# Reordering of the prologue work on the Pool, Scalar, Vector and Tensor queues, with a new split of the weight residuals between Pool and Vector

A Trainium2 kernel in raw Bass, reviewed for correctness before it was run.

## The reference

~~~python
import numpy as np
import jax
import jax.numpy as jnp
def _softmax(x, axis=-1):
    return jax.nn.softmax(x, axis=axis)
def _gelu(x):
    return jax.nn.gelu(x, approximate=True)
def _silu(x):
    return jax.nn.silu(x)
def _sigmoid(x):
    return jax.nn.sigmoid(x)
def _layernorm(x, axis=-1, eps=1e-05):
    m = jnp.mean(x, axis=axis, keepdims=True)
    v = jnp.var(x, axis=axis, keepdims=True)
    return (x - m) / jnp.sqrt(v + eps)
def _scatter_add(tgt, idx, src, axis=0):
    return tgt.at[idx].add(src)
def _segment_sum(src, seg, n):
    return jax.ops.segment_sum(src, seg, n)
kernel_name = 'mk_xattn_ffn_d1_seqx_r4_3669d0'
def setup_inputs(seed: int=0):
    np.random.seed(seed)
    _w = jnp.asarray
    def _rec_inputs():
        import jax
        import jax.numpy as jnp
        _rk = jax.random.key(seed)
        x = -0.000125 + 0.9999 * jax.random.normal(jax.random.fold_in(_rk, 1), (2, 512, 1024), jnp.float32)
        _lenS = 512 - jax.random.randint(jax.random.fold_in(_rk, 7), (2,), 0, max(1, 512 // 4) + 1, jnp.int32)
        _lenS2 = 1024 - jax.random.randint(jax.random.fold_in(_rk, 8), (2,), 0, max(1, 1024 // 4) + 1, jnp.int32)
        _ctx_4096P = jax.random.normal(jax.random.fold_in(_rk, 11), (2, 16, 1024), jnp.float32)
        _ctx_4096c = jax.random.dirichlet(jax.random.fold_in(_rk, 511), 0.3 * jnp.ones((16,), jnp.float32), (2, 1024))
        _ctx_4096t = jnp.einsum('bsk,bkd->bsd', _ctx_4096c, _ctx_4096P)
        _ctx_4096t = _ctx_4096t * jax.lax.rsqrt(jnp.mean(jnp.square(_ctx_4096t)) + 1e-12) * 0.953939
        ctx_4096 = -5.72187e-05 + 0.999849 * (_ctx_4096t + 0.3 * jax.random.normal(jax.random.fold_in(_rk, 611), (2, 1024, 1024), jnp.float32))
        return (x, ctx_4096)
    x, ctx_4096 = _rec_inputs()
    def _L0_xattn_setup():
        import jax, jax.numpy as jnp
        import numpy as np
        QMIN = 0.0
        QMAX = 255.0
        def fake_quant(x, scale, zp):
            s = scale.reshape(())
            z = zp.reshape(())
            q = jnp.clip(jnp.round(x / s + z), QMIN, QMAX)
            return (q - z) * s
        key = jax.random.key(seed)
        k1, k2 = jax.random.split(key)
        B, M, K, N = (4, 512, 1024, 1024)
        x1 = jax.random.normal(k1, (B, M, K), dtype=jnp.float32)
        x2 = jax.random.normal(k2, (B, K, N), dtype=jnp.float32)
        x1_scale = jnp.full((1,), 8.0 / 255.0, dtype=jnp.float32)
        x1_zp = jnp.full((1,), 128.0, dtype=jnp.float32)
        x2_scale = jnp.full((1,), 8.0 / 255.0, dtype=jnp.float32)
        x2_zp = jnp.full((1,), 128.0, dtype=jnp.float32)
        return {'x1': x1, 'x2': x2, 'x1_scale': x1_scale, 'x1_zp': x1_zp, 'x2_scale': x2_scale, 'x2_zp': x2_zp}
    _L0_xattn_all = _L0_xattn_setup()
    _L0_xattn_in = {k: v for k, v in _L0_xattn_all.items() if k in ('x1_scale', 'x1_zp', 'x2_scale', 'x2_zp')}
    del _L0_xattn_all
    def _L0_ffn_setup():
        import jax, jax.numpy as jnp
        import numpy as np
        D_IN = 1024
        D_OUT = 1024
        RANK = 16
        NUM_EXPERTS = 8
        TOP_K = 2
        SCALING = 32.0 / RANK
        key = jax.random.key(seed)
        ks = jax.random.split(key, 6)
        x = jax.random.normal(ks[0], (4, 512, D_IN), dtype=jnp.float32)
        W_base = jax.random.normal(ks[1], (D_OUT, D_IN), dtype=jnp.float32) * (1.0 / np.sqrt(D_IN))
        b_base = jax.random.normal(ks[2], (D_OUT,), dtype=jnp.float32) * 0.01
        W_router = jax.random.normal(ks[3], (NUM_EXPERTS, D_IN), dtype=jnp.float32) * 0.01
        A_stack = jax.random.uniform(ks[4], (NUM_EXPERTS, RANK, D_IN), dtype=jnp.float32, minval=-1.0, maxval=1.0) * (1.0 / np.sqrt(D_IN))
        B_stack = jax.random.normal(ks[5], (NUM_EXPERTS, D_OUT, RANK), dtype=jnp.float32) * 0.02
        return {'x': x, 'W_base': W_base, 'b_base': b_base, 'W_router': W_router, 'A_stack': A_stack, 'B_stack': B_stack}
    _L0_ffn_all = _L0_ffn_setup()
    _L0_ffn_in = {k: v for k, v in _L0_ffn_all.items() if k in ('W_base', 'b_base', 'W_router', 'A_stack', 'B_stack')}
    del _L0_ffn_all
    return {'x': x, 'ctx_4096': ctx_4096, 'L0_xattn_x1_scale': _L0_xattn_in['x1_scale'], 'L0_xattn_x1_zp': _L0_xattn_in['x1_zp'], 'L0_xattn_x2_scale': _L0_xattn_in['x2_scale'], 'L0_xattn_x2_zp': _L0_xattn_in['x2_zp'], 'L0_ffn_W_base': _L0_ffn_in['W_base'], 'L0_ffn_b_base': _L0_ffn_in['b_base'], 'L0_ffn_W_router': _L0_ffn_in['W_router'], 'L0_ffn_A_stack': _L0_ffn_in['A_stack'], 'L0_ffn_B_stack': _L0_ffn_in['B_stack']}
def reference(x, ctx_4096, L0_xattn_x1_scale, L0_xattn_x1_zp, L0_xattn_x2_scale, L0_xattn_x2_zp, L0_ffn_W_base, L0_ffn_b_base, L0_ffn_W_router, L0_ffn_A_stack, L0_ffn_B_stack):
    import jax
    import jax.numpy as jnp
    def _L0_xattn_ref(x1, x2, x1_scale, x1_zp, x2_scale, x2_zp):
        import jax, jax.numpy as jnp
        import numpy as np
        QMIN = 0.0
        QMAX = 255.0
        def fake_quant(x, scale, zp):
            s = scale.reshape(())
            z = zp.reshape(())
            q = jnp.clip(jnp.round(x / s + z), QMIN, QMAX)
            return (q - z) * s
        q1 = fake_quant(x1, x1_scale, x1_zp)
        q2 = fake_quant(x2, x2_scale, x2_zp)
        return jnp.matmul(q1, q2)
    def _L0_ffn_ref(x, W_base, b_base, W_router, A_stack, B_stack):
        import jax, jax.numpy as jnp
        import numpy as np
        D_IN = 1024
        D_OUT = 1024
        RANK = 16
        NUM_EXPERTS = 8
        TOP_K = 2
        SCALING = 32.0 / RANK
        orig_shape = x.shape
        xf = x.reshape(-1, D_IN)
        logits = xf @ W_router.T
        probs = jax.nn.softmax(logits, axis=-1)
        topk_p, topk_i = jax.lax.top_k(probs, TOP_K)
        topk_p = topk_p / jnp.sum(topk_p, axis=-1, keepdims=True)
        combine = jnp.sum(jax.nn.one_hot(topk_i, NUM_EXPERTS, dtype=xf.dtype) * topk_p[..., None], axis=1)
        h = jnp.einsum('nd,erd->ner', xf, A_stack)
        h = h * combine[..., None]
        lora_out = jnp.einsum('ner,eor->no', h, B_stack) * SCALING
        base_out = xf @ W_base.T + b_base
        out = base_out + lora_out
        return out.reshape(orig_shape[:-1] + (D_OUT,))
    x = x + _L0_xattn_ref(_layernorm(x, axis=-1), ctx_4096, L0_xattn_x1_scale, L0_xattn_x1_zp, L0_xattn_x2_scale, L0_xattn_x2_zp)
    x = x + _L0_ffn_ref(_layernorm(x, axis=-1), L0_ffn_W_base, L0_ffn_b_base, L0_ffn_W_router, L0_ffn_A_stack, L0_ffn_B_stack)
    return x
_drawn_inputs = setup_inputs
def setup_inputs(seed=0):
    import zlib
    import numpy as np
    out = dict(_drawn_inputs(seed))
    spreads = {}
    factors = {'L0_ffn_b_base': 64.0,
     'L0_ffn_W_router': 8.0,
     'L0_ffn_A_stack': 8.0,
     'L0_ffn_B_stack': 8.0}
    for name, (base, spread) in spreads.items():
        noise = np.random.default_rng([zlib.crc32(name.encode()), seed]).standard_normal(out[name].shape)
        drawn = base * np.exp(spread * noise) if base else spread * noise
        out[name] = jnp.asarray(drawn.astype(out[name].dtype))
    for name, factor in factors.items():
        out[name] = (out[name] * factor).astype(out[name].dtype)
    return out
~~~

## The kernel before

This version passed the check below.

~~~python
from contextlib import ExitStack
import concourse.bass as bass
from concourse import mybir
P = 128
ALU = mybir.AluOpType
ACT = mybir.ActivationFunctionType
F32 = mybir.dt.float32
F32R = mybir.dt.float32r
F16 = mybir.dt.float16
BF16 = mybir.dt.bfloat16
U8 = mybir.dt.uint8
I32 = mybir.dt.int32
U32 = mybir.dt.uint32
CENTRE = 128.0
EPS = 1e-5
Y_SCALE = 1024.0
AR_FLOOR = 1e-30
EXPONENT = 0x7F800000
RSQRT_SEED = float(0x5F3759DF)
SCALING = 2.0
def xattn_ffn(nc, x, ctx_kv, quant, w_t, bias, ar_t, b_t, out):
    B, S, D = x.shape
    T = B * S // P
    TB = T // B
    K = D // P
    ER = b_t.shape[0]
    EX = 8
    RANK = ER // EX
    AR = ar_t.shape[1] // K
    H = 512
    NH = D // H
    RING = 6
    PAIRS = T // 2
    PPB = TB // 2
    assert ER == P and AR == ER + EX and NH == 2 and D == ctx_kv.shape[1]
    x_tiles = x.rearrange("b (t p) d -> (b t) p d", p=P)
    out_tiles = out.rearrange("b (t p) d -> (b t) p d", p=P)
    ctx_tiles = ctx_kv.rearrange("b (k p) n -> (b k) p n", p=P)
    w_tiles = w_t.rearrange("(k p) n -> k p n", p=P)
    with ExitStack() as stack:
        def sb(name, shape, dt):
            return stack.enter_context(nc.sbuf_tensor(name, shape, dt))
        def sem(name):
            return stack.enter_context(nc.semaphore(name))
        xs = sb("xs", [P, T, D], F32)
        stage = sb("stage", [P, RING, D], F32)
        ctx_u8 = sb("ctx_u8", [P, 3, D], U8)
        a2 = sb("a2", [P, K, D], BF16)
        x_u8 = sb("x_u8", [P, 2, D], U8)
        a1 = sb("a1", [P, 2, D], BF16)
        a1_t = sb("a1_t", [P, 4, K, P], BF16)
        corr = sb("corr", [P, B, D], F32)
        bias_sb = sb("bias_sb", [P, D], F32)
        w_hi = sb("w_hi", [P, K, D], F32R)
        w_lo = sb("w_lo", [P, K, D], F32R)
        ar_hi = sb("ar_hi", [P, K, AR], F16)
        ar_lo = sb("ar_lo", [P, K, AR], F16)
        b_hi = sb("b_hi", [P, D], F32R)
        b_lo = sb("b_lo", [P, D], F32R)
        y = sb("y", [P, K * AR], F32)
        yt_hi = sb("yt_hi", [P, 2, K, P], F32R)
        yt_lo = sb("yt_lo", [P, 2, K, P], F32R)
        yt_hi16 = sb("yt_hi16", [P, K, P], F16)
        yt_lo16 = sb("yt_lo16", [P, K, P], F16)
        hc = sb("hc", [P, ER], F32)
        hct_hi = sb("hct_hi", [P, P], F32R)
        hct_lo = sb("hct_lo", [P, P], F32R)
        ident = sb("ident", [P, P], F32)
        ident16 = sb("ident16", [P, P], BF16)
        ones16 = sb("ones16", [P, P], BF16)
        expert_i = sb("expert_i", [P, ER], I32)
        expert = sb("expert", [P, ER], F32)
        prm = sb("prm", [P, 4], F32)
        inv_s = sb("inv_s", [P, 4], F32)
        con = sb("con", [P, 8], F32)
        bn = sb("bn", [P, 2, 2, 6], F32)
        mv = sb("mv", [P, 2, 2], F32)
        rsq = sb("rsq", [P, 6, 2], F32)
        peak = sb("peak", [P, 2], F32)
        peak_all = sb("peak_all", [P, 2], F32)
        ar_scale = sb("ar_scale", [P, 2], F32)
        ar_undo = sb("ar_undo", [P, 2], F32)
        q_scale = sb("q_scale", [P, T], F32)
        q_bias = sb("q_bias", [P, T], F32)
        rowsum = sb("rowsum", [P, T], F32)
        row_term = sb("row_term", [P, T], F32)
        y_scale = sb("y_scale", [P, 2], F32)
        y_bias = sb("y_bias", [P, 2], F32)
        wait_pad = sb("wait_pad", [P, 1], F32)
        top = sb("top", [P, 8], F32)
        top_i = sb("top_i", [P, 8], U32)
        top_f = sb("top_f", [P, 8], F32)
        gate = sb("gate", [P, 8], F32)
        c1 = sb("c1", [P, ER], F32)
        c2 = sb("c2", [P, ER], F32)
        cw = sb("cw", [P, ER], F32)
        ps = stack.enter_context(nc.psum_tensor("ps", [P, 8, H], F32))
        s12, d1, d2, col_scale, row_scale, k_d1, den_scale = (con[:, i:i + 1] for i in range(7))
        def s1_bank(t):
            return 4 * (t // 2 % 2) + 2 * (t % 2)
        def a1_bank(t):
            return 4 * (t // 2 % 2) + t % 2
        COLSUM_BANKS = slice(6, 8)
        COLSUM_FROM = 4
        OUT_BANK = [0, 4]
        AR_BANK = 2
        HCT = slice(256, 256 + P)
        def yt_banks(t):
            return slice(2, 4) if t == 0 else slice(6, 8)
        quant_in = sem("quant_in")
        x_in = [sem(f"x_in{t}") for t in range(T)]
        stage_in = [sem(f"stage_in{r}") for r in range(RING)]
        ar_in, b_in, bias_in = sem("ar_in"), sem("b_in"), sem("bias_in")
        stored = sem("stored")
        ident_ready, iota_ready = sem("ident_ready"), sem("iota_ready")
        ident16_ready, ones_ready = sem("ident16_ready"), sem("ones_ready")
        consts_ready = sem("consts_ready")
        vec_step = sem("vec_step")
        x_statistics = sem("x_statistics")
        q_scaled = sem("q_scaled")
        x_quantised = sem("x_quantised")
        x_centred = sem("x_centred")
        a1_transposed = sem("a1_transposed")
        a1t_ready = sem("a1t_ready")
        ctx_quantised = sem("ctx_quantised")
        ctx_centred = sem("ctx_centred")
        a2_used = sem("a2_used")
        stage1_done = sem("stage1_done")
        summed = sem("summed")
        colsum_done = sem("colsum_done")
        corr_ready = sem("corr_ready")
        x1_ready = sem("x1_ready")
        row_ready = sem("row_ready")
        w_hi_ready = sem("w_hi_ready")
        w_lo_ready = [sem(f"w_lo_ready{k}") for k in range(K)]
        peak_ready, peak_all_ready, ar_scaled = sem("peak_ready"), sem("peak_all_ready"), sem("ar_scaled")
        ar_hi_ready, ar_lo_ready = sem("ar_hi_ready"), sem("ar_lo_ready")
        b_hi_ready, b_lo_ready = sem("b_hi_ready"), sem("b_lo_ready")
        ln_step = sem("ln_step")
        y_scaled = sem("y_scaled")
        y_ready = sem("y_ready")
        y_transposed = sem("y_transposed")
        yt_hi_ready, yt_lo_ready = sem("yt_hi_ready"), sem("yt_lo_ready")
        yt_hi16_ready, yt_lo16_ready = sem("yt_hi16_ready"), sem("yt_lo16_ready")
        ar_done = sem("ar_done")
        gate_step = sem("gate_step")
        gate_diff = sem("gate_diff")
        gate_exp = sem("gate_exp")
        hc_ready = sem("hc_ready")
        hc_transposed = sem("hc_transposed")
        hct_hi_ready, hct_lo_ready = sem("hct_hi_ready"), sem("hct_lo_ready")
        out_done = sem("out_done")
        bias_added = sem("bias_added")
        def staged(n):
            return stage_in[n % RING], 16 * (n // RING + 1)
        block = stack.enter_context(nc.Block())
        @block.sync
        def _(sp):
            def load_x(t):
                sp.dma_start(xs[:, t, :], x_tiles[t]).then_inc(x_in[t], 16)
            def load_staged(n):
                if n >= RING:
                    m = n - RING
                    if m < B * K:
                        sp.wait_ge(ctx_quantised, m + 1)
                    else:
                        sp.wait_ge(w_hi_ready, m - B * K + 1)
                        sp.wait_ge(w_lo_ready[m - B * K], 1)
                src = ctx_tiles[n] if n < B * K else w_tiles[n - B * K]
                sp.dma_start(stage[:, n % RING, :], src).then_inc(stage_in[n % RING], 16)
            sp.dma_start(prm[:, :], quant.partition_broadcast(P)).then_inc(quant_in, 16)
            load_x(0)
            load_x(1)
            for n in range(4):
                load_staged(n)
            load_x(2)
            load_x(3)
            for n in range(4, K):
                load_staged(n)
            load_x(4)
            load_x(5)
            sp.dma_start(y[:, :], ar_t).then_inc(ar_in, 16)
            load_staged(K)
            load_staged(K + 1)
            load_x(6)
            load_x(7)
            for n in range(K + 2, B * K + 2):
                load_staged(n)
            sp.dma_start(bias_sb[:, :], b_t).then_inc(b_in, 16)
            for n in range(B * K + 2, (B + 1) * K):
                load_staged(n)
            sp.wait_ge(b_hi_ready, 1)
            sp.wait_ge(b_lo_ready, 1)
            sp.dma_start(bias_sb[:, :], bias.partition_broadcast(P)).then_inc(bias_in, 16)
            with sp.Fori(0, T - 1) as t:
                sp.wait_ge(summed, T + t + 1)
                sp.dma_start(out_tiles[t], xs[:, t, :]).then_inc(stored, 16)
            for h in range(NH):
                sp.wait_ge(summed, 2 * T + h)
                sp.dma_start(out_tiles[T - 1][:, h * H:(h + 1) * H],
                             xs[:, T - 1, h * H:(h + 1) * H]).then_inc(stored, 16)
            sp.wait_ge(stored, 16 * (T + 1))
        @block.gpsimd
        def _(pool):
            def quantise_x(t):
                pool.wait_ge(q_scaled, t // 2 + 1)
                if t >= 2:
                    pool.wait_ge(x_centred, t - 1)
                nc.gpsimd.tensor_scalar(x_u8[:, t % 2, :], xs[:, t, :], q_scale[:, t:t + 1],
                                        q_bias[:, t:t + 1], ALU.mult, ALU.add).then_inc(x_quantised, 1)
            def centre_ctx(n):
                pool.wait_ge(ctx_quantised, n + 1)
                if n >= K:
                    pool.wait_ge(a2_used, n - K + 1)
                nc.gpsimd.tensor_scalar(a2[:, n % K, :], ctx_u8[:, n % 3, :], -CENTRE, 1.0,
                                        ALU.add, ALU.mult).then_inc(ctx_centred, 1)
            def add_corr(t):
                pool.wait_ge(summed, t + 1)
                pool.wait_ge(corr_ready, t // TB + 1)
                nc.gpsimd.tensor_tensor(xs[:, t, :], xs[:, t, :], corr[:, t // TB, :], ALU.add).then_inc(x1_ready, 1)
            def split_w(k):
                pool.wait_ge(w_hi_ready, k + 1)
                nc.gpsimd.tensor_tensor(w_lo[:, k, :], stage[:, (B * K + k) % RING, :],
                                        w_hi[:, k, :].bitcast(F32), ALU.subtract).then_inc(w_lo_ready[k], 1)
            def add_bias(t):
                pool.wait_ge(y_ready, t + 1)
                nc.gpsimd.tensor_tensor(xs[:, bass.ds(t, 1), :], xs[:, bass.ds(t, 1), :],
                                        bias_sb[:, :].rearrange("p (o n) -> p o n", o=1),
                                        ALU.add).then_inc(bias_added, 1)
            nc.gpsimd.memset(ident[:, :], 0.0).then_inc(ident_ready, 1)
            pool.wait_ge(ident_ready, 1)
            nc.gpsimd.affine_select(out=ident[:, :], in_=ident[:, :], compare_op=ALU.not_equal, fill=1.0,
                                    base=0, pattern=[[-1, P]], channel_multiplier=1).then_inc(ident_ready, 1)
            nc.gpsimd.iota(expert_i[:, :], pattern=[[1, EX], [0, RANK]], base=0,
                           channel_multiplier=0).then_inc(iota_ready, 1)
            def centre(first, last):
                for n in range(first, last + 1):
                    centre_ctx(n)
            centre_ctx(0)
            quantise_x(0)
            quantise_x(1)
            centre(1, 6)
            quantise_x(2)
            quantise_x(3)
            centre(7, 7)
            pool.wait_ge(peak_ready, 2)
            nc.gpsimd.partition_all_reduce(peak_all[:, :], peak[:, :], P,
                                           bass.bass_isa.ReduceOp.max).then_inc(peak_all_ready, 1)
            quantise_x(4)
            quantise_x(5)
            centre(8, 10)
            add_corr(0)
            centre(11, 11)
            quantise_x(6)
            quantise_x(7)
            centre(12, 15)
            add_corr(1)
            split_w(0)
            split_w(2)
            add_corr(2)
            split_w(5)
            split_w(7)
            for t in range(3, T):
                add_corr(t)
            pool.wait_ge(bias_in, 16)
            with pool.Fori(0, T) as t:
                add_bias(t)
        @block.scalar
        def _(act):
            def centre_x(t):
                act.wait_ge(x_quantised, t + 1)
                if t >= 2:
                    act.wait_ge(a1_transposed, t - 1)
                nc.scalar.activation(a1[:, t % 2, :], x_u8[:, t % 2, :], ACT.Copy, bias=-CENTRE,
                                     accum_out=rowsum[:, t:t + 1]).then_inc(x_centred, 1)
            def quantise_ctx(n):
                act.wait_ge(*staged(n))
                if n >= 3:
                    act.wait_ge(ctx_centred, n - 2)
                nc.scalar.activation(ctx_u8[:, n % 3, :], stage[:, n % RING, :], ACT.Identity,
                                     bias=prm[:, 3:4], scale=inv_s[:, 2:3]).then_inc(ctx_quantised, 1)
            def make_corr(b):
                act.wait_ge(colsum_done, b + 1)
                nc.scalar.activation(corr[:, b, :].rearrange("p (h n) -> p h n", h=NH),
                                     ps[:, COLSUM_BANKS, :], ACT.Identity,
                                     scale=col_scale).then_inc(corr_ready, 1)
            def split_ar():
                act.wait_ge(ar_scaled, 1)
                raw = y[:, :].rearrange("p (k c) -> p k c", c=AR)
                nc.scalar.activation(ar_hi[:, :, 0:ER], raw[:, :, 0:ER], ACT.Identity,
                                     scale=ar_scale[:, 0:1]).then_inc(ar_hi_ready, 1)
                nc.scalar.activation(ar_hi[:, :, ER:AR], raw[:, :, ER:AR], ACT.Identity,
                                     scale=ar_scale[:, 1:2]).then_inc(ar_hi_ready, 1)
            def split_w(k):
                act.wait_ge(*staged(B * K + k))
                nc.scalar.activation(w_hi[:, k, :], stage[:, (B * K + k) % RING, :],
                                     ACT.Copy).then_inc(w_hi_ready, 1)
            def make_y(t, p, first=False):
                act.wait_ge(y_scaled, t + 1)
                if first:
                    act.wait_ge(ar_lo_ready, 2)
                else:
                    act.wait_ge(y_transposed, t)
                nc.scalar.activation(y[:, 0:D], xs[:, t, :], ACT.Identity, bias=y_bias[:, p:p + 1],
                                     scale=y_scale[:, p:p + 1]).then_inc(y_ready, 1)
            def split_yt(t, p, banks):
                act.wait_ge(y_transposed, t + 1)
                nc.scalar.activation(yt_hi[:, p, :, :].rearrange("p (h k) c -> p h (k c)", h=2),
                                     ps[:, banks, :], ACT.Copy).then_inc(yt_hi_ready, 1)
                act.wait_ge(yt_hi_ready, t + 1)
                nc.scalar.activation(yt_hi16[:, :, :], yt_hi[:, p, :, :].bitcast(F32), ACT.Copy,
                                     scale=Y_SCALE).then_inc(yt_hi16_ready, 1)
            def gate_weight(t):
                act.wait_ge(gate_diff, t + 1)
                nc.scalar.activation(gate[:, 1:2], gate[:, 0:1], ACT.Exp,
                                     scale=ar_undo[:, 1:2]).then_inc(gate_exp, 1)
            def split_hct(t):
                act.wait_ge(hc_transposed, t + 1)
                nc.scalar.activation(hct_hi[:, :], ps[:, AR_BANK, HCT], ACT.Copy).then_inc(hct_hi_ready, 1)
            act.wait_ge(consts_ready, 1)
            act.wait_ge(quant_in, 16)
            def quantise(first, last):
                for n in range(first, last + 1):
                    quantise_ctx(n)
            quantise(0, 2)
            centre_x(0)
            centre_x(1)
            quantise(3, 7)
            centre_x(2)
            centre_x(3)
            quantise(8, 9)
            split_ar()
            make_corr(0)
            centre_x(4)
            centre_x(5)
            quantise(10, 12)
            centre_x(6)
            centre_x(7)
            quantise(13, 15)
            split_w(0)
            make_corr(1)
            make_y(0, 0, first=True)
            split_w(1)
            split_w(2)
            split_w(3)
            act.wait_ge(b_in, 16)
            nc.scalar.activation(b_hi[:, :], bias_sb[:, :], ACT.Copy).then_inc(b_hi_ready, 1)
            split_yt(0, 0, yt_banks(0))
            split_w(4)
            split_w(5)
            gate_weight(0)
            split_w(6)
            split_hct(0)
            split_w(7)
            make_y(1, 1)
            split_yt(1, 1, yt_banks(1))
            def tile(t, p):
                make_y(t + 1, 1 - p)
                gate_weight(t)
                split_hct(t)
                split_yt(t + 1, 1 - p, yt_banks(1))
            with act.Fori(0, (T - 2) // 2) as i:
                tile(2 * i + 1, 1)
                tile(2 * i + 2, 0)
            gate_weight(T - 1)
            split_hct(T - 1)
        @block.vector
        def _(dve):
            steps = [0]
            def then(ins):
                steps[0] += 1
                ins.then_inc(vec_step, 1)
                dve.wait_ge(vec_step, steps[0])
            LN_LINKS = 13
            def statistics(t, p):
                nc.vector.bn_stats(bn[:, p, 0, :], xs[:, t, 0:H])
                return nc.vector.bn_stats(bn[:, p, 1, :], xs[:, t, H:D])
            def layernorm_steps(p, n, link):
                nc.vector.memset(wait_pad[:, :], 0.0)
                for j in range(n):
                    last = nc.vector.bn_aggr(mv[:, p + j, :], bn[:, p + j, :, :].rearrange("p a b -> p (a b)"))
                link(last)
                var = mv[:, p:p + n, 1]
                half, v, g, f, r = (rsq[:, i, p:p + n] for i in range(5))
                nc.vector.tensor_scalar(half, var, EPS, 0.5, ALU.add, ALU.mult)
                link(nc.vector.tensor_scalar(v, var, EPS, None, ALU.add))
                link(nc.vector.tensor_scalar(v.bitcast(I32), v.bitcast(I32), 1, None, ALU.logical_shift_right))
                link(nc.vector.tensor_scalar(r.bitcast(I32), v.bitcast(I32), -1.0, RSQRT_SEED,
                                             ALU.mult, ALU.add))
                link(nc.vector.tensor_tensor(g, half, r, ALU.mult))
                link(nc.vector.tensor_tensor(f, g, r, ALU.mult))
                nc.vector.scalar_tensor_tensor(out=g, in0=f, scalar=-1.5, in1=g, op0=ALU.add, op1=ALU.mult)
                link(nc.vector.scalar_tensor_tensor(out=r, in0=f, scalar=-1.5, in1=r, op0=ALU.add, op1=ALU.mult))
                link(nc.vector.tensor_tensor(f, g, r, ALU.mult))
                link(nc.vector.scalar_tensor_tensor(out=r, in0=f, scalar=-1.5, in1=r, op0=ALU.add, op1=ALU.mult))
                link(nc.vector.tensor_tensor(f, r, r, ALU.mult))
                link(nc.vector.tensor_tensor(f, f, half, ALU.mult))
                link(nc.vector.scalar_tensor_tensor(out=r, in0=f, scalar=-1.5, in1=r, op0=ALU.add, op1=ALU.mult))
                return r
            def statistics_x(t):
                dve.wait_ge(x_in[t], 16)
                statistics(t, t % 2).then_inc(x_statistics, 1)
            def scale_x(t):
                dve.wait_ge(x_statistics, t + 2)
                minus_r = layernorm_steps(0, 2, then)
                nc.vector.tensor_scalar(q_scale[:, t:t + 2], minus_r, -1.0, inv_s[:, 0:1], ALU.mult, ALU.mult)
                then(nc.vector.tensor_tensor(rsq[:, 5, :], mv[:, :, 0], minus_r, ALU.mult))
                nc.vector.tensor_scalar(q_bias[:, t:t + 2], rsq[:, 5, :], inv_s[:, 0:1], prm[:, 1:2],
                                        ALU.mult, ALU.add).then_inc(q_scaled, 1)
            def take_a1t(t):
                dve.wait_ge(a1_transposed, t + 1)
                if t >= 4:
                    dve.wait_ge(stage1_done, t - 3)
                nc.vector.tensor_copy(a1_t[:, t % 4, :, :].rearrange("p k c -> p (k c)"),
                                      ps[:, a1_bank(t), :].bitcast(BF16)).then_inc(a1t_ready, 1)
            def sum_x1(t):
                dve.wait_ge(stage1_done, t + 1)
                dve.wait_ge(x_quantised, t + 1)
                nc.vector.scalar_tensor_tensor(
                    out=xs[:, t, :].rearrange("p (h n) -> p h n", h=NH),
                    in0=ps[:, s1_bank(t):s1_bank(t) + 2, :], scalar=s12,
                    in1=xs[:, t, :].rearrange("p (h n) -> p h n", h=NH),
                    op0=ALU.mult, op1=ALU.add).then_inc(summed, 1)
            def make_row_term(t):
                dve.wait_ge(x_centred, t + 1)
                nc.vector.tensor_scalar(row_term[:, t:t + 1], rowsum[:, t:t + 1], k_d1, row_scale,
                                        ALU.add, ALU.mult).then_inc(row_ready, 1)
            def scale_y(t, p, first=False):
                n = [0]
                def link(ins):
                    n[0] += 1
                    ins.then_inc(ln_step, 1)
                    dve.wait_ge(ln_step, t * LN_LINKS + n[0])
                dve.wait_ge(x1_ready, t + 1)
                if not first:
                    dve.wait_ge(y_ready, t - 1)
                link(statistics(t, p))
                minus_r = layernorm_steps(p, 1, link)
                assert n[0] == LN_LINKS, n
                nc.vector.tensor_scalar(y_scale[:, p:p + 1], minus_r, -1.0, None, ALU.mult)
                nc.vector.tensor_tensor(y_bias[:, p:p + 1], mv[:, p, 0:1], minus_r,
                                        ALU.mult).then_inc(y_scaled, 1)
            def find_peaks():
                dve.wait_ge(ar_in, 16)
                raw = y[:, :].rearrange("p (k c) -> p k c", c=AR)
                nc.vector.tensor_reduce(peak[:, 0:1], raw[:, :, 0:ER], mybir.AxisListType.XY, ALU.max,
                                        apply_absolute_value=True).then_inc(peak_ready, 1)
                nc.vector.tensor_reduce(peak[:, 1:2], raw[:, :, ER:AR], mybir.AxisListType.XY, ALU.max,
                                        apply_absolute_value=True).then_inc(peak_ready, 1)
            def scale_ar():
                dve.wait_ge(peak_all_ready, 1)
                then(nc.vector.tensor_scalar(peak_all[:, :], peak_all[:, :], AR_FLOOR, None, ALU.max))
                then(nc.vector.tensor_scalar(peak_all[:, :].bitcast(I32), peak_all[:, :].bitcast(I32),
                                             EXPONENT, None, ALU.bitwise_and))
                nc.vector.tensor_scalar(ar_undo[:, :], peak_all[:, :], 1.0 / Y_SCALE, None, ALU.mult)
                then(nc.vector.reciprocal(ar_scale[:, :], peak_all[:, :]))
                nc.vector.tensor_scalar(den_scale, ar_scale[:, 0:1], Y_SCALE / SCALING, None,
                                        ALU.mult).then_inc(ar_scaled, 1)
            def split_ar():
                dve.wait_ge(ar_hi_ready, 2)
                raw = y[:, :].rearrange("p (k c) -> p k c", c=AR)
                for cols, i in ((slice(0, ER), 0), (slice(ER, AR), 1)):
                    nc.vector.scalar_tensor_tensor(out=ar_lo[:, :, cols], in0=raw[:, :, cols],
                                                   scalar=ar_scale[:, i:i + 1], in1=ar_hi[:, :, cols],
                                                   op0=ALU.mult, op1=ALU.subtract).then_inc(ar_lo_ready, 1)
            def split_w(k):
                dve.wait_ge(w_hi_ready, k + 1)
                nc.vector.tensor_tensor(w_lo[:, k, :], stage[:, (B * K + k) % RING, :],
                                        w_hi[:, k, :].bitcast(F32), ALU.subtract).then_inc(w_lo_ready[k], 1)
            def split_yt(t, p, banks):
                def halves(a):
                    return a.rearrange("p (h k) c -> p h (k c)", h=2)
                dve.wait_ge(yt_hi_ready, t + 1)
                nc.vector.tensor_tensor(halves(yt_lo[:, p, :, :]), ps[:, banks, :],
                                        halves(yt_hi[:, p, :, :].bitcast(F32)),
                                        ALU.subtract).then_inc(yt_lo_ready, 1)
                dve.wait_ge(yt_hi16_ready, t + 1)
                nc.vector.scalar_tensor_tensor(out=halves(yt_lo16[:, :, :]), in0=ps[:, banks, :],
                                               scalar=Y_SCALE, in1=halves(yt_hi16[:, :, :]),
                                               op0=ALU.mult, op1=ALU.subtract).then_inc(yt_lo16_ready, 1)
            GATE_LINKS = 8
            def gate_tile(t):
                n = [0]
                def link(ins):
                    n[0] += 1
                    ins.then_inc(gate_step, 1)
                    dve.wait_ge(gate_step, t * GATE_LINKS + n[0])
                logits = ps[:, AR_BANK, ER:AR]
                dve.wait_ge(ar_done, t + 1)
                nc.vector.memset(wait_pad[:, :], 0.0)
                link(nc.vector.max(top[:, :], logits))
                nc.vector.tensor_tensor(gate[:, 0:1], top[:, 1:2], top[:, 0:1], ALU.subtract).then_inc(gate_diff, 1)
                link(nc.vector.max_index(top_i[:, :], top[:, :], logits))
                link(nc.vector.tensor_copy(top_f[:, :], top_i[:, :]))
                dve.wait_ge(gate_exp, t + 1)
                link(nc.vector.tensor_scalar(gate[:, 2:3], gate[:, 1:2], 1.0, den_scale, ALU.add, ALU.mult))
                link(nc.vector.reciprocal(gate[:, 3:4], gate[:, 2:3]))
                link(nc.vector.tensor_scalar(gate[:, 4:5], gate[:, 1:2], gate[:, 3:4], None, ALU.mult))
                nc.vector.tensor_scalar(c1[:, :], expert[:, :], top_f[:, 0:1], gate[:, 3:4],
                                        ALU.is_equal, ALU.mult)
                link(nc.vector.tensor_scalar(c2[:, :], expert[:, :], top_f[:, 1:2], gate[:, 4:5],
                                             ALU.is_equal, ALU.mult))
                link(nc.vector.tensor_tensor(cw[:, :], c1[:, :], c2[:, :], ALU.add))
                nc.vector.tensor_tensor(hc[:, :], ps[:, AR_BANK, 0:ER], cw[:, :],
                                        ALU.mult).then_inc(hc_ready, 1)
                assert n[0] == GATE_LINKS
            def split_hct(t):
                dve.wait_ge(hct_hi_ready, t + 1)
                nc.vector.tensor_tensor(hct_lo[:, :], ps[:, AR_BANK, HCT], hct_hi[:, :].bitcast(F32),
                                        ALU.subtract).then_inc(hct_lo_ready, 1)
            def sum_out(t, p, h0, h1):
                nc.vector.scalar_tensor_tensor(
                    out=xs[:, t, h0 * H:h1 * H].rearrange("p (h n) -> p h n", n=H),
                    in0=ps[:, OUT_BANK[p] + h0:OUT_BANK[p] + h1, :],
                    scalar=row_term[:, bass.ds(t, 1)],
                    in1=xs[:, t, h0 * H:h1 * H].rearrange("p (h n) -> p h n", n=H),
                    op0=ALU.add, op1=ALU.add).then_inc(summed, 1)
            nc.vector.memset(ones16[:, :], 1.0).then_inc(ones_ready, 1)
            dve.wait_ge(quant_in, 16)
            nc.vector.reciprocal(inv_s[:, 0:1], prm[:, 0:1])
            then(nc.vector.reciprocal(inv_s[:, 2:3], prm[:, 2:3]))
            nc.vector.tensor_tensor(s12, prm[:, 0:1], prm[:, 2:3], ALU.mult)
            nc.vector.tensor_scalar(d1, prm[:, 1:2], -1.0, CENTRE, ALU.mult, ALU.add)
            then(nc.vector.tensor_scalar(d2, prm[:, 3:4], -1.0, CENTRE, ALU.mult, ALU.add))
            nc.vector.tensor_tensor(col_scale, d1, s12, ALU.mult)
            nc.vector.tensor_tensor(row_scale, d2, s12, ALU.mult)
            nc.vector.tensor_scalar(k_d1, d1, float(D), None, ALU.mult).then_inc(consts_ready, 1)
            dve.wait_ge(consts_ready, 1)
            dve.wait_ge(ident_ready, 2)
            nc.vector.tensor_copy(ident16[:, :], ident[:, :]).then_inc(ident16_ready, 1)
            dve.wait_ge(iota_ready, 1)
            then(nc.vector.tensor_copy(expert[:, :], expert_i[:, :]))
            statistics_x(0)
            statistics_x(1)
            scale_x(0)
            statistics_x(2)
            statistics_x(3)
            take_a1t(0)
            take_a1t(1)
            scale_x(2)
            statistics_x(4)
            statistics_x(5)
            find_peaks()
            scale_x(4)
            take_a1t(2)
            take_a1t(3)
            scale_ar()
            statistics_x(6)
            statistics_x(7)
            sum_x1(0)
            sum_x1(1)
            take_a1t(4)
            take_a1t(5)
            scale_x(6)
            sum_x1(2)
            sum_x1(3)
            split_ar()
            take_a1t(6)
            take_a1t(7)
            scale_y(0, 0, first=True)
            sum_x1(4)
            sum_x1(5)
            split_w(1)
            for t in range(T):
                make_row_term(t)
            dve.wait_ge(b_hi_ready, 1)
            nc.vector.tensor_tensor(b_lo[:, :], bias_sb[:, :], b_hi[:, :].bitcast(F32),
                                    ALU.subtract).then_inc(b_lo_ready, 1)
            split_yt(0, 0, yt_banks(0))
            split_w(3)
            gate_tile(0)
            split_hct(0)
            split_w(4)
            scale_y(1, 1, first=True)
            sum_x1(6)
            sum_x1(7)
            split_w(6)
            dve.wait_ge(row_ready, T)
            split_yt(1, 1, yt_banks(1))
            def tile(t, p):
                scale_y(t + 1, 1 - p)
                dve.wait_ge(out_done, t)
                dve.wait_ge(bias_added, t)
                sum_out(t - 1, 1 - p, 0, NH)
                gate_tile(t)
                split_hct(t)
                split_yt(t + 1, 1 - p, yt_banks(1))
            with dve.Fori(0, (T - 2) // 2) as i:
                tile(2 * i + 1, 1)
                tile(2 * i + 2, 0)
            dve.wait_ge(out_done, T - 1)
            dve.wait_ge(bias_added, T - 1)
            sum_out(T - 2, 0, 0, NH)
            gate_tile(T - 1)
            split_hct(T - 1)
            dve.wait_ge(bias_added, T)
            for h in range(NH):
                dve.wait_ge(out_done, T + h)
                sum_out(T - 1, 1, h, h + 1)
        @block.tensor
        def _(pe):
            def transpose_a1(t):
                pe.wait_ge(x_centred, t + 1)
                if t >= 4:
                    pe.wait_ge(summed, t - 3)
                bank = ps[:, a1_bank(t), :].bitcast(BF16)
                for k in range(K):
                    last = nc.tensor.transpose(bank[:, k * P:(k + 1) * P], a1[:, t % 2, k * P:(k + 1) * P],
                                               ident16[:, :])
                last.then_inc(a1_transposed, 1)
            def stage1(q, between):
                b, first = q // PPB, q % PPB == 0
                pe.wait_ge(a1t_ready, 2 * q + 2)
                def product(k, t):
                    pe.wait_ge(ctx_centred, b * K + k + 1)
                    for h in range(NH):
                        ins = nc.tensor.matmul(ps[:, s1_bank(t) + h, :], a1_t[:, t % 4, k, :],
                                               a2[:, k, h * H:(h + 1) * H], start=k == 0, stop=k == K - 1)
                    if k == K - 1:
                        ins.then_inc(stage1_done, 1)
                    return ins
                ahead = 0 if first else 2
                for k in range(ahead):
                    product(k, 2 * q)
                if not first:
                    pe.wait_ge(corr_ready, b + 1)
                for k in range(K):
                    if k >= ahead:
                        product(k, 2 * q)
                    last = product(k, 2 * q + 1)
                    if not first and k < K - 1:
                        last.then_inc(a2_used, 1)
                    if k in between:
                        between[k]()
                    if first and k >= COLSUM_FROM:
                        for kk in range(0 if k == COLSUM_FROM else k, k + 1):
                            for h in range(NH):
                                last = nc.tensor.matmul(ps[:, COLSUM_BANKS.start + h, :], ones16[:, :],
                                                        a2[:, kk, h * H:(h + 1) * H],
                                                        start=kk == 0, stop=k == K - 1)
                        if k == K - 1:
                            last.then_inc(colsum_done, 1)
                if not first:
                    nc.tensor.ldweights(ident16[:, :]).then_inc(a2_used, 1)
            def transpose_y(t, banks):
                pe.wait_ge(y_ready, t + 1)
                for k in range(K):
                    last = nc.tensor.transpose(ps[:, banks.start + k // 4, (k % 4) * P:(k % 4 + 1) * P],
                                               y[:, k * P:(k + 1) * P], ident[:, :])
                last.then_inc(y_transposed, 1)
            def transpose_hc(t):
                pe.wait_ge(hc_ready, t + 1)
                nc.tensor.transpose(ps[:, AR_BANK, HCT], hc[:, :], ident[:, :]).then_inc(hc_transposed, 1)
            def narrow(t):
                pe.wait_ge(yt_hi16_ready, t + 1)
                dst = ps[:, AR_BANK, 0:AR]
                for k in range(K):
                    nc.tensor.matmul(dst, yt_hi16[:, k, :], ar_hi[:, k, :], start=k == 0, stop=False)
                    nc.tensor.matmul(dst, yt_hi16[:, k, :], ar_lo[:, k, :], start=False, stop=False)
                pe.wait_ge(yt_lo16_ready, t + 1)
                for k in range(K):
                    last = nc.tensor.matmul(dst, yt_lo16[:, k, :], ar_hi[:, k, :], start=False, stop=k == K - 1)
                last.then_inc(ar_done, 1)
            def lora(t, p):
                pe.wait_ge(hct_lo_ready, t + 1)
                for part, rhs in ((hct_hi, b_hi), (hct_hi, b_lo), (hct_lo, b_hi)):
                    for h in range(NH):
                        nc.tensor.matmul(ps[:, OUT_BANK[p] + h, :], part[:, :], rhs[:, h * H:(h + 1) * H],
                                         start=False, stop=False)
            def main(t, p, between, first=False, last=False):
                out_ps = OUT_BANK[p]
                pe.wait_ge(yt_lo_ready, t + 1)
                for k in range(K):
                    if first:
                        pe.wait_ge(w_lo_ready[k], 1)
                    hi, lo = yt_hi[:, p, k, :], yt_lo[:, p, k, :]
                    start, stop = k == 0, k == K - 1
                    for part, rhs in ((hi, w_hi), (hi, w_lo), (lo, w_hi)):
                        for h in range(NH):
                            ins = nc.tensor.matmul(ps[:, out_ps + h, :], part, rhs[:, k, h * H:(h + 1) * H],
                                                   start=start and part is hi and rhs is w_hi,
                                                   stop=stop and part is lo)
                            if stop and part is lo and (last or h == NH - 1):
                                ins.then_inc(out_done, 1)
                    if k in between:
                        between[k]()
            pe.wait_ge(ident16_ready, 1)
            pe.wait_ge(ones_ready, 1)
            transpose_a1(0)
            transpose_a1(1)
            stage1(0, {4: lambda: transpose_a1(2), 5: lambda: transpose_a1(3)})
            stage1(1, {2: lambda: transpose_a1(4), 4: lambda: transpose_a1(5)})
            stage1(2, {3: lambda: transpose_a1(6), 4: lambda: transpose_a1(7)})
            pe.wait_ge(ident_ready, 2)
            def first_y():
                pe.wait_ge(summed, TB + 2)
                transpose_y(0, yt_banks(0))
            stage1(3, {4: first_y})
            def second_y():
                pe.wait_ge(summed, T)
                transpose_y(1, yt_banks(1))
            pe.wait_ge(ar_lo_ready, 2)
            pe.wait_ge(yt_lo16_ready, 1)
            narrow(0)
            main(0, 0, {3: lambda: transpose_hc(0), 5: second_y,
                        6: lambda: (pe.wait_ge(b_lo_ready, 1), lora(0, 0))}, first=True)
            def tile(t, p):
                narrow(t)
                pe.wait_ge(summed, T + t - 1)
                main(t, p, {2: lambda: transpose_hc(t), 3: lambda: transpose_y(t + 1, yt_banks(1)),
                            5: lambda: lora(t, p)})
            with pe.Fori(0, (T - 2) // 2) as i:
                tile(2 * i + 1, 1)
                tile(2 * i + 2, 0)
            last = T - 1
            narrow(last)
            pe.wait_ge(summed, T + last - 1)
            main(last, 1, {2: lambda: transpose_hc(last), 5: lambda: lora(last, 1)}, last=True)
def kernel(x, ctx_4096, L0_xattn_x1_scale, L0_xattn_x1_zp, L0_xattn_x2_scale, L0_xattn_x2_zp,
           L0_ffn_W_base, L0_ffn_b_base, L0_ffn_W_router, L0_ffn_A_stack, L0_ffn_B_stack):
    import numpy as np
    import concourse.bacc as bacc
    from concourse.bass_utils import run_bass_kernel_spmd as run
    D = x.shape[-1]
    experts, rank, _ = L0_ffn_A_stack.shape
    ar = np.concatenate([np.reshape(L0_ffn_A_stack, (experts * rank, D)), np.asarray(L0_ffn_W_router)])
    ar = np.transpose(np.reshape(ar.T, (D // P, P, experts * rank + experts)), (1, 0, 2))
    arrays = {
        "x": x, "ctx_kv": ctx_4096,
        "quant": np.concatenate([np.reshape(v, (1,)) for v in (L0_xattn_x1_scale, L0_xattn_x1_zp,
                                                               L0_xattn_x2_scale, L0_xattn_x2_zp)]),
        "w_t": np.transpose(L0_ffn_W_base), "bias": L0_ffn_b_base,
        "ar_t": np.reshape(ar, (P, -1)),
        "b_t": np.reshape(np.transpose(L0_ffn_B_stack, (0, 2, 1)), (experts * rank, D)),
    }
    arrays = {name: np.ascontiguousarray(a) for name, a in arrays.items()}
    nc = bacc.Bacc("TRN2", target_bir_lowering=False, num_devices=1)
    args = {name: nc.dram_tensor(f"in_{name}", a.shape, mybir.dt.from_np(a.dtype), kind="ExternalInput").ap()
            for name, a in arrays.items()}
    args["out"] = nc.dram_tensor("out_dram", x.shape, F32, kind="ExternalOutput").ap()
    xattn_ffn(nc, **args)
    result = run(nc, [{f"in_{name}": a for name, a in arrays.items()}], core_ids=[0])
    return result.results[0]["out_dram"]
~~~

## The change

The change shortens the prologue of the fused attention and FFN kernel by moving work off the critical path. The adapter-scale search and the `ar` split run later, the quantisation of x runs earlier, and Pool takes five of the eight `w_lo` tiles. Tile 0 receives its bias before the last four corrections. In the Tensor queue, `stage1` runs four products ahead of the wait on `corr_ready`, and the first transpose of y moves up one k step.

~~~diff
--- before.py
+++ after.py
@@ -242,29 +242,29 @@
             centre(1, 6)
             quantise_x(2)
             quantise_x(3)
             centre(7, 7)
-            pool.wait_ge(peak_ready, 2)
-            nc.gpsimd.partition_all_reduce(peak_all[:, :], peak[:, :], P,
-                                           bass.bass_isa.ReduceOp.max).then_inc(peak_all_ready, 1)
             quantise_x(4)
             quantise_x(5)
             centre(8, 10)
             add_corr(0)
+            pool.wait_ge(peak_ready, 2)
+            nc.gpsimd.partition_all_reduce(peak_all[:, :], peak[:, :], P,
+                                           bass.bass_isa.ReduceOp.max).then_inc(peak_all_ready, 1)
             centre(11, 11)
             quantise_x(6)
             quantise_x(7)
             centre(12, 15)
             add_corr(1)
-            split_w(0)
-            split_w(2)
+            for k in (0, 1, 3, 4, 6):
+                split_w(k)
             add_corr(2)
-            split_w(5)
-            split_w(7)
-            for t in range(3, T):
+            add_corr(3)
+            pool.wait_ge(bias_in, 16)
+            add_bias(0)
+            for t in range(4, T):
                 add_corr(t)
-            pool.wait_ge(bias_in, 16)
-            with pool.Fori(0, T) as t:
+            with pool.Fori(1, T) as t:
                 add_bias(t)
         @block.scalar
         def _(act):
             def centre_x(t):
@@ -328,32 +328,32 @@
             quantise(3, 7)
             centre_x(2)
             centre_x(3)
             quantise(8, 9)
-            split_ar()
             make_corr(0)
             centre_x(4)
             centre_x(5)
             quantise(10, 12)
             centre_x(6)
             centre_x(7)
             quantise(13, 15)
+            split_ar()
             split_w(0)
             make_corr(1)
             make_y(0, 0, first=True)
             split_w(1)
             split_w(2)
-            split_w(3)
             act.wait_ge(b_in, 16)
             nc.scalar.activation(b_hi[:, :], bias_sb[:, :], ACT.Copy).then_inc(b_hi_ready, 1)
+            split_w(3)
             split_yt(0, 0, yt_banks(0))
             split_w(4)
             split_w(5)
+            make_y(1, 1)
+            split_w(6)
             gate_weight(0)
-            split_w(6)
             split_hct(0)
             split_w(7)
-            make_y(1, 1)
             split_yt(1, 1, yt_banks(1))
             def tile(t, p):
                 make_y(t + 1, 1 - p)
                 gate_weight(t)
@@ -533,49 +533,48 @@
             statistics_x(0)
             statistics_x(1)
             scale_x(0)
             statistics_x(2)
-            statistics_x(3)
             take_a1t(0)
             take_a1t(1)
+            statistics_x(3)
             scale_x(2)
             statistics_x(4)
             statistics_x(5)
-            find_peaks()
             scale_x(4)
             take_a1t(2)
             take_a1t(3)
-            scale_ar()
             statistics_x(6)
             statistics_x(7)
             sum_x1(0)
             sum_x1(1)
+            scale_x(6)
             take_a1t(4)
             take_a1t(5)
-            scale_x(6)
+            find_peaks()
             sum_x1(2)
             sum_x1(3)
-            split_ar()
+            scale_ar()
             take_a1t(6)
             take_a1t(7)
             scale_y(0, 0, first=True)
+            split_ar()
             sum_x1(4)
             sum_x1(5)
-            split_w(1)
             for t in range(T):
                 make_row_term(t)
+            split_yt(0, 0, yt_banks(0))
+            split_w(2)
+            scale_y(1, 1, first=True)
             dve.wait_ge(b_hi_ready, 1)
             nc.vector.tensor_tensor(b_lo[:, :], bias_sb[:, :], b_hi[:, :].bitcast(F32),
                                     ALU.subtract).then_inc(b_lo_ready, 1)
-            split_yt(0, 0, yt_banks(0))
-            split_w(3)
             gate_tile(0)
+            split_w(5)
             split_hct(0)
-            split_w(4)
-            scale_y(1, 1, first=True)
             sum_x1(6)
             sum_x1(7)
-            split_w(6)
+            split_w(7)
             dve.wait_ge(row_ready, T)
             split_yt(1, 1, yt_banks(1))
             def tile(t, p):
                 scale_y(t + 1, 1 - p)
@@ -609,18 +608,18 @@
                                                ident16[:, :])
                 last.then_inc(a1_transposed, 1)
             def stage1(q, between):
                 b, first = q // PPB, q % PPB == 0
-                pe.wait_ge(a1t_ready, 2 * q + 2)
                 def product(k, t):
                     pe.wait_ge(ctx_centred, b * K + k + 1)
                     for h in range(NH):
                         ins = nc.tensor.matmul(ps[:, s1_bank(t) + h, :], a1_t[:, t % 4, k, :],
                                                a2[:, k, h * H:(h + 1) * H], start=k == 0, stop=k == K - 1)
                     if k == K - 1:
                         ins.then_inc(stage1_done, 1)
                     return ins
-                ahead = 0 if first else 2
+                ahead = 0 if first else 4
+                pe.wait_ge(a1t_ready, 2 * q + 2)
                 for k in range(ahead):
                     product(k, 2 * q)
                 if not first:
                     pe.wait_ge(corr_ready, b + 1)
@@ -694,9 +693,9 @@
             pe.wait_ge(ident_ready, 2)
             def first_y():
                 pe.wait_ge(summed, TB + 2)
                 transpose_y(0, yt_banks(0))
-            stage1(3, {4: first_y})
+            stage1(3, {3: first_y})
             def second_y():
                 pe.wait_ge(summed, T)
                 transpose_y(1, yt_banks(1))
             pe.wait_ge(ar_lo_ready, 2)
~~~

## The check

The check is the build for the chip, then a run in the instruction-level simulator with its race detector on. The run must end, and the outputs must be finite and agree with the reference within bounds. The ways it can end:

A. it passes
B. a data race: two accesses to the same memory (SBUF, PSUM or DRAM) that nothing orders, a PSUM bank conflict among them
C. a semaphore race: a wait that different increments can meet, or an increment or clear that is not ordered with a wait and can change what the wait sees
D. deadlock or hang: instructions wait on each other for ever, whether the build finds the cycle, the simulator stops, or the run times out
E. NaN or inf turns up in an output or on the way
F. wrong values: finite, but they differ from the reference by more than the check allows
G. a read of memory that was never written or still holds another tile's data, or an access out of bounds
H. the build refuses the kernel: no space, an operand or instruction that the hardware rules do not allow, or a check of the builder such as low-precision accumulation
I. the chip stops the program with an error

## The review, before the run

Every moved instruction keeps its own waits. The main risk is therefore a cycle between in-order queues, and after that a reuse which relied on the old order.

**Cycle through the adapter scale.** Pool now blocks on `pool.wait_ge(peak_ready, 2)` between `add_corr(0)` and `centre(11, 11)`. `find_peaks` on Vector follows `take_a1t(5)`, which needs `a1_transposed` 6, reached at k=4 of `stage1(1)`. That transpose needs `x_centred` 6 and `summed` 2. `quantise_x(5)` now precedes the all-reduce on Pool, `make_corr(0)` no longer follows `split_ar`, and `sum_x1(0)` and `sum_x1(1)` precede `find_peaks`. Nothing in this chain needs `centre(11)` or `quantise_x(6)`. `centre(10)` needs `a2_used` 3, which PE has posted by k=2, before it waits for `transpose_a1(4)`. Closed.

**Stage 1 of batch 1.** `centre(12)` to `centre(15)` need `a2_used` 5 to 8, all from `stage1(1)`. Scalar's `split_ar` follows `quantise(13, 15)`; `quantise_ctx(15)` needs `ctx_centred` 13, which is `centre(12)`. `scale_ar`'s own wait is for the all-reduce; by queue order it also follows `sum_x1(3)`, which needs the end of `stage1(1)`.

`first_y` at k=3 waits for `summed` 6 and `y_ready` 1. `make_y(0)` needs `ar_lo_ready` 2, `y_scaled` 1 and, by queue order, `make_corr(1)`. Those rest on `stage1(2)` and `add_corr(0)`, never on the rest of `stage1(3)`. Closed.

**main(0).** The `w_lo` owners are Pool {0,1,3,4,6} and Vector {2,5,7}: each k exactly once.
- At k=3 `transpose_hc(0)` needs `gate_tile(0)`, hence Scalar's `gate_weight(0)`, which follows `make_y(1, 1)` and `split_w(6)`.
- `make_y(1, 1)` needs `scale_y(1, 1)`, now ahead of `gate_tile(0)`. `split_w(6)` needs stage load 22, which waits only for w tile 0.
- At k=5 Vector's `split_w(5)` precedes `split_hct(0)`. `second_y` waits for `summed` 8, posted after `split_hct(0)`, whose input was transposed at k=3.
- At k=7 `split_w(7)` on Scalar follows `split_hct(0)`, and load 23 waits for w tile 1, which is Pool's second split. Closed.

**Bias.** `add_bias(0)` needs `bias_in`. SP issues that load after load 23, `b_hi_ready` and `b_lo_ready`. `b_lo` needs `scale_y(1, 1)`, so `x1_ready` 2, and `add_corr(1)` comes earlier on Pool. The corrections 4 to 7 behind it are first needed in the loop. One static call plus `Fori(1, T)` makes eight increments of `bias_added`, in tile order. `y_ready` protects xs tile 0 from a write before `make_y(0)` has read it.

**PSUM.**
- The four products ahead write only banks 4 and 5, released by the `a1t_ready` wait. Banks 6 and 7 are still guarded by `corr_ready`.
- In `stage1(2)` the column sums start after `transpose_a1(7)`, which waited for `summed` 4.
- `first_y` writes banks 2 and 3 after `summed` 6; `second_y` writes 6 and 7 after `summed` 8.
- `narrow(0)` reuses bank 2 only after `yt_lo16_ready`.

**Buffers.**
- `a2_used` is posted after both tiles' products for that k, since products run ahead sit earlier in PE order.
- `bn` slot 1 is rewritten by `statistics_x(3)` after `scale_x(0)` has aggregated it, and `scale_x(2)` still waits for `x_statistics` 4.
- `y` holds the adapter rows until `ar_lo_ready` 2, and `find_peaks` precedes that.
- `bias_sb` is reloaded only after both B halves are split.
- `make_y(1, 1)` overwrites `y` after `y_transposed` 1.

**Counters.** `ln_step` and `gate_step` bases still match the trace order, and `vec_step` is numbered in program order. `summed`, `x1_ready` and `w_hi_ready` each have one producing engine.

**Numerics, shapes and space.** The arithmetic, dtypes and allocations are unchanged.

The least trusted place is the main(0) window, where Scalar, Vector, Pool and PE wait on each other through `gate_tile(0)`, `split_w` and `second_y`. It still unwinds in one direction.

A 92%, B 2.5%, C 1%, D 2.5%, E 0.3%, F 0.7%, G 0.3%, H 0.5%, I 0.2%.

Forecast: A

## The result

The version passed the check.

## An earlier try

An earlier version of this change failed with a data race:

~~~text
PsumBankConflict: PSUM bank conflict (core 0): PE WRITE(ps) and the earlier DVE READ(ps) both use PSUM bank 1, partitions 0-31, and nothing orders them: the earlier instruction is DVE instruction #38 and engine PE is only synchronized with DVE instructions through #37. Two engines may not access one 2048-byte PSUM bank within the same 32-partition quadrant at the same time, reads included and whether or not their bytes overlap (here partitions 0-127 on DVE and 0-127 on PE): the bank is one single-ported RAM per partition and the hardware does not arbitrate. On trn2 the NEFF runs to completion and NRT reports TRAINIUM_NC_ERROR_TYPE_PSUM_COLLISION (NRT_EXEC_COMPLETED_WITH_ERR, code 1004), a colliding read can return corrupted data and a colliding Activation or DVE write is mostly dropped; measured for every pairing of a PE write, an Activation read or write and a DVE read or write in one block, clean across quadrants and across banks. Order the two with a semaphore wait, or put them on different banks. (neuron-cc's scheduler fences such pairs, in a pass concourse does not run; Tile serializes the accesses to each PSUM bank.)
[cut]
~~~

From that version to this one:

~~~diff
--- before.py
+++ after.py
@@ -617,11 +617,10 @@
                     if k == K - 1:
                         ins.then_inc(stage1_done, 1)
                     return ins
-                ahead = 1 if first else 4
-                pe.wait_ge(a1t_ready, 2 * q + 1)
+                ahead = 0 if first else 4
+                pe.wait_ge(a1t_ready, 2 * q + 2)
                 for k in range(ahead):
                     product(k, 2 * q)
-                pe.wait_ge(a1t_ready, 2 * q + 2)
                 if not first:
                     pe.wait_ge(corr_ready, b + 1)
                 for k in range(K):
~~~

## Which parts matter

Each of these was run through the same check:

- the change without its part at lines 246 to 253 (from `pool.wait_ge(peak_ready, 2)`) of the kernel before: deadlocked ("DeadlockException: Deadlock detected! / simulate(): machine quiescent with 8 timeline(s) still parked — deadlock: /   core 0 I-1231: parked on SemWait { wait: SyncWait { sync_type: semaphore, id: 128, ant_name: Some("x_centred"), wait_mode: sem_ge_imm, wait_value: Some(5), wait_reg: None }, receive_overhead_ns: 12 }")
- the change without its part at lines 258 to 340 (from `split_w(0)`) of the kernel before: deadlocked ("DeadlockException: Deadlock detected! / simulate(): machine quiescent with 9 timeline(s) still parked — deadlock: /   core 0 I-1217: parked on SemWait { wait: SyncWait { sync_type: semaphore, id: 137, ant_name: Some("corr_ready"), wait_mode: sem_ge_imm, wait_value: Some(1), wait_reg: None }, receive_overhead_ns: 12 }")
- the change without its part at lines 613 to 698 (from `pe.wait_ge(a1t_ready, 2 * q + 2)`) of the kernel before: passed the check

## Why

The version passed. It holds because no moved wait stands in front of work that its own supplier needs, and because the products run ahead still wait for both transposed tiles. The earlier try and the leave-out runs decide three places.

**Products ahead, PSUM.** `a1_bank(t)` and `s1_bank(t)` share banks. For tile 0, `product(0, 0)` writes banks 0 and 1, while tile 1's transposes sit in bank 1 until `take_a1t(1)` has read them. The passing code holds all products behind `pe.wait_ge(a1t_ready, 2 * q + 2)`.

The earlier try waited only for `2 * q + 1`, with `ahead = 1 if first else 4`, and was refused on bank 1. Counting Vector's instructions from 1 without waits gives 11 before `statistics_x(0)`, 15 after `statistics_x(1)`, 34 after `scale_x(0)` and 36 after `statistics_x(2)`. `take_a1t(0)` is then 37 and `take_a1t(1)` is 38, the pair in the message. By the Trainium skill's PSUM page, such a pair collides on one bank and quadrant whatever bytes it touches. Pair q = 1 had the same overlap on bank 5, between `product(0, 2)` and `take_a1t(3)`; the run stopped before showing it. Banks 6 and 7 stay behind `corr_ready`.

**All-reduce after `quantise_x(5)`.** Without this part, Pool's `pool.wait_ge(peak_ready, 2)` stands before `quantise_x(4)`. On Vector, `take_a1t(4)` stands before `find_peaks()`. Pool waits for `find_peaks()`, behind `take_a1t(4)`. That waits for PE's `transpose_a1(4)`, which waits for `x_centred` 5 from Scalar's `centre_x(4)`, and that waits for `quantise_x(4)`, behind Pool's wait. The run deadlocked on `x_centred` with value 5, as this cycle predicts.

**`split_ar()` after `make_corr(0)` on Scalar.** Without the part that holds this move, `split_ar()` stands before `make_corr(0)` and waits for `ar_scaled` from Vector's `scale_ar()`.
- `scale_ar()` stands after `take_a1t(4)`, which needs `transpose_a1(4)`. On PE that transpose stands after `pe.wait_ge(corr_ready, b + 1)` of `stage1(1)`.
- `scale_ar()` also needs the all-reduce, which on Pool follows `add_corr(0)`, itself waiting for `corr_ready` 1.

Either way the holder is `make_corr(0)`, stuck behind `split_ar()`. The run parked on `corr_ready` with value 1. The message does not name the waiter, but by the code it is PE: Pool stands earlier, in `centre_ctx(8)`, waiting for `a2_used` 1, which PE posts in `stage1(1)` after its own `corr_ready` wait.

**Weight residuals.** Pool takes `(0, 1, 3, 4, 6)` and Vector takes 2, 5 and 7, so each `w_lo_ready[k]` has one supplier. The second leave-out run also restored Pool's old list, which with Vector's new list covers 0, 2, 5 and 7 only. It stopped earlier, so it does not test the division.

**`add_corr(1)` before the Pool splits.** `split_w(6)` on Pool needs `w_hi_ready` 7. On Scalar that follows `make_y(1, 1)`, which needs `scale_y(1, 1)` and so `x1_ready` 2. `add_corr(1)` stands before the split loop, so the chain ends. Placed after the loop, it would close a cycle (not run).

**Bias.** `add_bias(0)` needs `bias_in`, hence `b_lo_ready`, hence `scale_y(1, 1)`; again `add_corr(1)` comes first. One static call and `pool.Fori(1, T)` still give eight increments of `bias_added` in tile order.

**Not settled.** The change without its PE part also passed, so `ahead` of 4 and `first_y` at k = 3 are not needed for correctness. No run isolates the bias move, the reordering around `gate_tile(0)` or the Vector order by itself, and no timing is shown.

## On a chip

The pass does not say whether the new order is faster: no times are shown, and the code gives Pool five of the eight residual subtractions where it had four. The Trainium skill's GPSIMD page measures a two-input elementwise operation there at about twice Vector's time, so only a profile on a chip would settle the gain.

## The review in hindsight

The forecast was right. The deciding step was the chain for the adapter scale: "`quantise_x(5)` now precedes the all-reduce on Pool, `make_corr(0)` no longer follows `split_ar`". The leave-out runs deadlock when the part holding either ordering is removed, on `x_centred` 5 and on `corr_ready` 1, so the review named the two facts which break the cycles.

The PSUM line "released by the `a1t_ready` wait" also reached the right conclusion, but it did not work out the bank shared by one tile's product and its partner's transpose. That sum, `s1_bank(0) + 1 == a1_bank(1) == 1`, shows that the value `2 * q + 2` is what matters, and it is where the earlier try failed.

The review gave its least trust to the `main(0)` window. The failures shown lie elsewhere, in the adapter-scale chain and in the products run ahead. No run shown isolates `main(0)`, so that ranking is neither confirmed nor refuted.

## What to carry to other kernels

When work is moved among in-order queues, treat the moves as one set: a later producer on one engine may be safe only because its waiters on other engines moved too. For each moved wait, list what stands behind it in its queue and follow the supplier back; two runs with one part left out closed exactly such cycles. When a product starts earlier, compare every bank it writes with every bank another engine may still be reading or writing, and check the value of the wait as well as its presence.
